# Attention operand rows loaded per term and per half batch straight from DRAM, and the last group's natural-layout stores moved into the distances block

A Trainium2 kernel in raw Bass, reviewed for correctness before it was run.

## The reference

~~~python
import numpy as np
import jax
import jax.numpy as jnp
def _softmax(x, axis=-1):
    return jax.nn.softmax(x, axis=axis)
def _gelu(x):
    return jax.nn.gelu(x, approximate=True)
def _silu(x):
    return jax.nn.silu(x)
def _sigmoid(x):
    return jax.nn.sigmoid(x)
def _layernorm(x, axis=-1, eps=1e-05):
    m = jnp.mean(x, axis=axis, keepdims=True)
    v = jnp.var(x, axis=axis, keepdims=True)
    return (x - m) / jnp.sqrt(v + eps)
def _scatter_add(tgt, idx, src, axis=0):
    return tgt.at[idx].add(src)
def _segment_sum(src, seg, n):
    return jax.ops.segment_sum(src, seg, n)
kernel_name = 'mk_adaln_d1_jaxref_r4_66d669'
def setup_inputs(seed: int=0):
    np.random.seed(seed)
    _w = jnp.asarray
    def _L0_attn_setup():
        import jax, jax.numpy as jnp
        import numpy as np
        H = 16
        E = 256
        D = E // H
        M = 256
        EPS = 1e-12
        key = jax.random.key(seed)
        ks = jax.random.split(key, 12)
        s = 0.02
        B, S = (8, 256)
        return {'hidden_states': jax.random.normal(ks[0], (B, S, E), jnp.float32), 'Wq': jax.random.normal(ks[1], (E, E), jnp.float32) * s, 'bq': jnp.zeros((E,), jnp.float32), 'Wk': jax.random.normal(ks[2], (E, E), jnp.float32) * s, 'bk': jnp.zeros((E,), jnp.float32), 'Wv': jax.random.normal(ks[3], (E, E), jnp.float32) * s, 'bv': jnp.zeros((E,), jnp.float32), 'dist_emb': jax.random.normal(ks[4], (2 * M - 1, D), jnp.float32) * s, 'Wo': jax.random.normal(ks[5], (E, E), jnp.float32) * s, 'bo': jnp.zeros((E,), jnp.float32), 'ln_gamma': jnp.ones((E,), jnp.float32), 'ln_beta': jnp.zeros((E,), jnp.float32)}
    _L0_attn_in = _L0_attn_setup()
    def _L0_ffn_setup():
        import jax, jax.numpy as jnp
        import numpy as np
        B, T, D_IN, D_OUT = (4, 512, 256, 256)
        N_EXPERTS, N_ACTIVE = (8, 2)
        key = jax.random.key(seed)
        k1, k2, k3, k4, k5 = jax.random.split(key, 5)
        s_in = 1.0 / np.sqrt(D_IN)
        x = jax.random.normal(k1, (B, T, D_IN), dtype=jnp.float32)
        w_router = jax.random.uniform(k2, (N_EXPERTS, D_IN), jnp.float32, -s_in, s_in)
        b_router = jax.random.uniform(k3, (N_EXPERTS,), jnp.float32, -s_in, s_in)
        w_experts = jax.random.uniform(k4, (N_EXPERTS, D_OUT, D_IN), jnp.float32, -s_in, s_in)
        b_experts = jax.random.uniform(k5, (N_EXPERTS, D_OUT), jnp.float32, -s_in, s_in)
        return {'x': x, 'w_router': w_router, 'b_router': b_router, 'w_experts': w_experts, 'b_experts': b_experts}
    _L0_ffn_in = _L0_ffn_setup()
    _L0_c = _w((lambda *s: np.random.randn(*s).astype(np.float32) * 0.05)(16, 256))
    _L0_wmod = _w((lambda *s: np.random.randn(*s).astype(np.float32) * 0.05)(256, 6 * 256) * 256 ** (-0.5))
    _d = {'L0_attn_hidden_states': _L0_attn_in['hidden_states'], 'L0_attn_Wq': _L0_attn_in['Wq'], 'L0_attn_bq': _L0_attn_in['bq'], 'L0_attn_Wk': _L0_attn_in['Wk'], 'L0_attn_bk': _L0_attn_in['bk'], 'L0_attn_Wv': _L0_attn_in['Wv'], 'L0_attn_bv': _L0_attn_in['bv'], 'L0_attn_dist_emb': _L0_attn_in['dist_emb'], 'L0_attn_Wo': _L0_attn_in['Wo'], 'L0_attn_bo': _L0_attn_in['bo'], 'L0_attn_ln_gamma': _L0_attn_in['ln_gamma'], 'L0_attn_ln_beta': _L0_attn_in['ln_beta'], 'L0_ffn_w_router': _L0_ffn_in['w_router'], 'L0_ffn_b_router': _L0_ffn_in['b_router'], 'L0_ffn_w_experts': _L0_ffn_in['w_experts'], 'L0_ffn_b_experts': _L0_ffn_in['b_experts'], 'L0_c': _L0_c, 'L0_wmod': _L0_wmod}
    _x0 = _d['L0_attn_hidden_states']
    _d['L0_attn_hidden_states'] = jax.random.normal(jax.random.fold_in(jax.random.key(seed), 1), (16, 512, 256), dtype=_x0.dtype)
    del _x0
    return _d
def reference(L0_attn_hidden_states, L0_attn_Wq, L0_attn_bq, L0_attn_Wk, L0_attn_bk, L0_attn_Wv, L0_attn_bv, L0_attn_dist_emb, L0_attn_Wo, L0_attn_bo, L0_attn_ln_gamma, L0_attn_ln_beta, L0_ffn_w_router, L0_ffn_b_router, L0_ffn_w_experts, L0_ffn_b_experts, L0_c, L0_wmod):
    def _L0_attn_ref(hidden_states, Wq, bq, Wk, bk, Wv, bv, dist_emb, Wo, bo, ln_gamma, ln_beta):
        import jax, jax.numpy as jnp
        import numpy as np
        H = 16
        E = 256
        D = E // H
        M = 256
        EPS = 1e-12
        B, S, _ = hidden_states.shape
        def heads(x):
            return x.reshape(B, S, H, D).transpose(0, 2, 1, 3)
        q = heads(hidden_states @ Wq + bq)
        k = heads(hidden_states @ Wk + bk)
        v = heads(hidden_states @ Wv + bv)
        scores = jnp.einsum('bhqd,bhkd->bhqk', q, k)
        pos_l = jnp.arange(S)[:, None]
        pos_r = jnp.arange(S)[None, :]
        dist_idx = pos_l - pos_r + M - 1
        pos_emb = dist_emb[dist_idx]
        rel_q = jnp.einsum('bhld,lrd->bhlr', q, pos_emb)
        rel_k = jnp.einsum('bhrd,lrd->bhlr', k, pos_emb)
        scores = (scores + rel_q + rel_k) / jnp.sqrt(jnp.asarray(D, scores.dtype))
        probs = jax.nn.softmax(scores, axis=-1)
        ctx = jnp.einsum('bhqk,bhkd->bhqd', probs, v)
        ctx = ctx.transpose(0, 2, 1, 3).reshape(B, S, E)
        h = ctx @ Wo + bo + hidden_states
        mu = jnp.mean(h, axis=-1, keepdims=True)
        var = jnp.mean(jnp.square(h - mu), axis=-1, keepdims=True)
        out = (h - mu) * jax.lax.rsqrt(var + EPS) * ln_gamma + ln_beta
        return out
    def _L0_ffn_ref(x, w_router, b_router, w_experts, b_experts):
        import jax, jax.numpy as jnp
        import numpy as np
        B, T, D_IN, D_OUT = (4, 512, 256, 256)
        N_EXPERTS, N_ACTIVE = (8, 2)
        gamma = jax.nn.softmax(jnp.einsum('btd,ed->bte', x, w_router) + b_router, axis=-1)
        _, expert_ids = jax.lax.top_k(gamma, N_ACTIVE)
        mask = (expert_ids[..., None] == jnp.arange(N_EXPERTS)).any(axis=-2)
        y_all = jnp.einsum('btd,eod->bteo', x, w_experts) + b_experts
        y = jnp.einsum('bte,bteo->bto', mask.astype(x.dtype), y_all)
        return y
    x = L0_attn_hidden_states
    mod = (_silu(L0_c) @ L0_wmod).reshape(L0_c.shape[0], 6, 1, -1)
    sa, ca, ga, sb, cb, gb = (mod[:, 0], mod[:, 1], mod[:, 2], mod[:, 3], mod[:, 4], mod[:, 5])
    ga = (2 * (ga >= 0) - 1) * jnp.maximum(jnp.abs(ga), 0.25)
    gb = (2 * (gb >= 0) - 1) * jnp.maximum(jnp.abs(gb), 0.25)
    h = _layernorm(x, axis=-1) * (1 + ca) + sa
    x = x + ga * _L0_attn_ref(h, L0_attn_Wq, L0_attn_bq, L0_attn_Wk, L0_attn_bk, L0_attn_Wv, L0_attn_bv, L0_attn_dist_emb, L0_attn_Wo, L0_attn_bo, L0_attn_ln_gamma, L0_attn_ln_beta)
    h = _layernorm(x, axis=-1) * (1 + cb) + sb
    x = x + gb * _L0_ffn_ref(h, L0_ffn_w_router, L0_ffn_b_router, L0_ffn_w_experts, L0_ffn_b_experts)
    return x
_drawn_inputs = setup_inputs
def setup_inputs(seed=0):
    import zlib
    import numpy as np
    out = dict(_drawn_inputs(seed))
    spreads = {'L0_attn_bq': (0.0, 0.8),
     'L0_attn_bk': (0.0, 2.0),
     'L0_attn_bv': (0.0, 0.38),
     'L0_attn_bo': (0.0, 0.308),
     'L0_attn_ln_gamma': (1.0, 0.2),
     'L0_attn_ln_beta': (0.0, 0.1)}
    factors = {'L0_attn_Wq': 8.0,
     'L0_attn_Wk': 8.0,
     'L0_attn_Wv': 7.136,
     'L0_attn_dist_emb': 8.0,
     'L0_attn_Wo': 3.45,
     'L0_ffn_b_experts': 4.674}
    for name, (base, spread) in spreads.items():
        noise = np.random.default_rng([zlib.crc32(name.encode()), seed]).standard_normal(out[name].shape)
        drawn = base * np.exp(spread * noise) if base else spread * noise
        out[name] = jnp.asarray(drawn.astype(out[name].dtype))
    for name, factor in factors.items():
        out[name] = (out[name] * factor).astype(out[name].dtype)
    return out
~~~

## The kernel before

This version passed the check below.

Parts that the change does not touch are left out, as marked.

~~~python
from contextlib import ExitStack
import concourse.bass as bass
from concourse import mybir
F32 = mybir.dt.float32
BF16 = mybir.dt.bfloat16
U32 = mybir.dt.uint32
ALU = mybir.AluOpType
ACT = mybir.ActivationFunctionType
P = 128
NB, S, E = 16, 512, 256
H = 16
D = E // H
M = 256
KC = E // P
TT = S // P
NE = 8
EPS_LN = 1e-5
EPS_ATTN = 1e-12
A_PARTS = (0, 1, 2, 0, 1, 0)
B_PARTS = (0, 0, 0, 1, 1, 2)
ROWS = len(A_PARTS) * D
D_B_PARTS = (0, 0, 1, 1, 2, 0)
LOADED = ((0, 0, 2 * D), (5 * D, 2 * D, D))
COPIED = ((2 * D, 0, 2 * D), (4 * D, 0, D))
SD = 3 * D
LOADS = 16 * len(LOADED)
GB = P // H
EARLY = 12
NG = NB // GB
CW = 64
NC = S // CW
TB = 128
NT = S // TB
TAB = 2 * S
WIN = 2 * TB
RPITCH = NT * TB * TB + 1024
NQ = 4
QW = TB // NQ
SA, CA1, GAG, GAB, SB, CB1, GB_ = range(7)
NMOD = 7
def later(engine, semaphore, value):
    if isinstance(value, int) and value <= 0:
        return
    engine.wait_ge(semaphore, value)
def rows_of(parts):
    runs, at = [], 0
    while at < len(parts):
# ... lines 48 to 53 left out
A_RUNS, B_RUNS = rows_of(A_PARTS), rows_of(B_PARTS)
T_PAIR = 2 * D
T_Q_LOADED, T_Q_COPY = ((0, 0, T_PAIR), (4 * D, 2 * D, D), (5 * D, 0, D)), T_PAIR
T_K_LOADED, T_K_COPY = ((0, 0, T_PAIR), (2 * D, 2 * D, D), (3 * D, 0, D)), 2 * T_PAIR
def modulation(nc, ins, mod_d, tab_d):
    ctx = ExitStack()
    with ctx:
        def sb(name, shape, dt=F32):
            return ctx.enter_context(nc.sbuf_tensor(name, shape, dt))
        def sem(name):
            return ctx.enter_context(nc.semaphore(name))
# ... lines 65 to 83 left out
        pm = ctx.enter_context(nc.psum_tensor("m_psum", [NB, 3, 512], F32))
# ... lines 85 to 94 left out
        with nc.Block() as block:
            @block.sync
            def _(sp):
# ... lines 98 to 103 left out
                for row, part in enumerate(D_B_PARTS):
                    sp.dma_start(tab_d[row * D:(row + 1) * D, :], parts[:, part, :]).then_inc(stored, 16)
                sp.wait_ge(mod_done, 1)
                sp.dma_start(mod_d[:, :, :], mod[:]).then_inc(stored, 16)
                sp.wait_ge(stored, 16 * (len(D_B_PARTS) + 1))
            @block.scalar
            def _(act_e):
# ... lines 111 to 121 left out
            def _(dve):
                done = [0, 0]
                def then(instruction):
                    done[0] += 1
                    instruction.then_inc(step, 1)
                    dve.wait_ge(step, done[0])
                def then_t(instruction):
                    done[1] += 1
                    instruction.then_inc(t_step, 1)
                    dve.wait_ge(t_step, done[1])
                dve.wait_ge(exp_done, 1)
                then(nc.vector.tensor_scalar_add(den[:], en[:], 1.0))
# ... lines 134 to 141 left out
                then_t(nc.vector.tensor_copy(parts[:, 1, :], res[:]))
                nc.vector.tensor_tensor(parts[:, 2, :], res[:], parts[:, 1, :], ALU.subtract).then_inc(table_done, 1)
                dve.wait_ge(mod_product, 1)
                m6 = pm[:, :, :].rearrange("b n (a f) -> b (n a) f", a=2)
# ... lines 146 to 167 left out
def projections(nc, ins, mod_d, tab_d, h_d, n_d, rows_d, v_d, nat, n_stored, early, nb=NB):
    tab, k_early, tab_loaded, k_loaded, k_copied = early
    ctx = ExitStack()
    with ctx:
        def sb(name, shape, dt=F32):
            return ctx.enter_context(nc.sbuf_tensor(name, shape, dt))
        def ps(name, shape, dt=F32):
            return ctx.enter_context(nc.psum_tensor(name, shape, dt))
        def sem(name):
            return ctx.enter_context(nc.semaphore(name))
# ... lines 178 to 236 left out
        with nc.Block() as block:
            @block.sync
            def _(sp):
# ... lines 240 to 243 left out
                sp.dma_start(bv[:], ins["bv"].partition_broadcast(P)).then_inc(w_loaded, 16)
                def store_nat(g, i):
                    to = n_d[i][g].rearrange("r (p t) n -> p r (t n)", t=TT)
                    for s in range(3):
                        out, value = n_out(6 * (GB * g + GB - 1) + 3 * i + s)
                        sp.wait_ge(out, value)
                        sp.dma_start(to[:, s * D:(s + 1) * D, :],
                                     nat[:, i, s * D:(s + 1) * D].rearrange("p r t n -> p r (t n)")
                                     ).then_inc(n_stored[i][s], 16)
                def load_early():
                    sp.dma_start(tab[:], tab_d[:, :]).then_inc(tab_loaded, 16)
                    for s in range(3):
                        sp.wait_ge(n_stored[1][s], 16)
                    for c in range(2):
                        for row, first, rows in LOADED:
                            sp.dma_start(k_early[row:row + rows, c].rearrange("r l n -> r (l n)"),
                                         n_d[1][0, first:first + rows, c * QW:(c + 1) * QW, :].rearrange("r l n -> r (l n)")
                                         ).then_inc(k_loaded[c], 16)
                def store_rows(b, i):
                    u = b % 2
                    for s in range(3):
                        sp.wait_ge(part_done[s], 2 * b + i + 1)
                    to = rows_d[i][b].rearrange("(c r) h w -> c (r h) w", c=3 * KC).rearrange("c p w -> p c w")
                    sp.dma_start(to, part[:, u, i].rearrange("p s c w -> p (s c) w")).then_inc(rows_stored[u][i], 16)
                for b in range(nb):
                    u = b % 2
                    sp.wait_ge(h_done, b + 1)
                    sp.dma_start(h_v[b], h[:, u]).then_inc(h_stored[u], 16)
                    if b:
                        store_rows(b - 1, 1)
                    if b and b % GB == 0:
                        store_nat(b // GB - 1, 1)
                    sp.wait_ge(vs_done, b + 1)
                    sp.dma_start(v_d[b], vs[:, u].rearrange("p h t d -> p (h t d)")).then_inc(v_stored[u], 16)
                    store_rows(b, 0)
                    if b == nb - 1:
                        store_rows(b, 1)
                    if b % GB == GB - 1:
                        store_nat(b // GB, 0)
                    if b == EARLY:
                        load_early()
                store_nat(NG - 1, 1)
                for u in range(2):
                    sp.wait_ge(h_stored[u], 16 * (nb // 2))
                    sp.wait_ge(v_stored[u], 16 * (nb // 2))
                    for i in range(2):
                        sp.wait_ge(rows_stored[u][i], 16 * (nb // 2))
            @block.gpsimd
            def _(pool):
                def load(b):
                    u = b % 2
                    later(pool, h_done, b - 1)
                    pool.dma_start(x[:, u], x_v[b]).then_inc(x_loaded[u], 16)
                    pool.dma_start(md[:, u], mod_d[b, SA:CA1 + 1, :].partition_broadcast(P)).then_inc(x_loaded[u], 16)
                load(0)
                load(1)
                nc.gpsimd.memset(ident[:], 0.0).then_inc(ident_zero, 1)
                pool.wait_ge(ident_zero, 1)
                nc.gpsimd.affine_select(out=ident[:], in_=ident[:], compare_op=ALU.not_equal, fill=1.0,
                                        base=0, pattern=[[-1, P]], channel_multiplier=1).then_inc(ident_step, 1)
                pool.wait_ge(ident_step, 1)
                nc.gpsimd.tensor_copy(identb[:], ident[:]).then_inc(ident_done, 1)
                for b in range(nb):
                    u = b % 2
# ... lines 308 to 326 left out
            def _(pe):
# ... lines 328 to 338 left out
                def make_qk(b, i, c):
# ... lines 340 to 347 left out
                    if c == KC - 1:
                        last.then_inc(qk_done, 1)
                def make_v(b, half):
                    u = b % 2
                    for t in range(2 * half, 2 * half + 2):
# ... lines 353 to 391 left out
            def _(act):
# ... lines 393 to 414 left out
                def empty_parts(b, i, s):
# ... lines 416 to 418 left out
                    to, src = nat_of(b, m)
                    nc.scalar.activation(to, src, ACT.Copy).then_inc(n_out_act, 1)
                take_root(0)
                take_root(1)
# ... lines 423 to 441 left out
            def _(dve):
                dve.wait_ge(w_loaded, 96)
                NSTEP = 7
                def counted(b, done):
                    count = [done]
                    def then(instruction):
# ... lines 448 to 497 left out
                def empty_parts(b, i):
# ... lines 499 to 501 left out
                    to, src = nat_of(b, m)
                    nc.vector.tensor_copy(to, src).then_inc(n_out_dve, 1)
                for b in range(2):
                    take_stats(b)
# ... lines 506 to 520 left out
def distances(nc, n_d, r_d, nat, n_stored, early, ng=NG):
    tab, k_early, tab_loaded, k_loaded, k_copied = early
    ctx = ExitStack()
    with ctx:
        def sb(name, shape, dt=F32):
            return ctx.enter_context(nc.sbuf_tensor(name, shape, dt))
        def sem(name):
            return ctx.enter_context(nc.semaphore(name))
        UNIT = 1024
        QL = UNIT // TB
        KR = UNIT // TB
        NU = TB * TB // UNIT
        LEAD = 4
        NP = 8
        UQ = NU // NQ
        COPIES = len(COPIED)
        flat = nat.rearrange("p i r t n -> p (i r t n)")
        BLOCK = QW * P
# ... lines 539 to 544 left out
        pq = [ctx.enter_context(nc.psum_tensor(f"d_pq{u}", [P, QL, TB], F32)) for u in range(2)]
        pk = [ctx.enter_context(nc.psum_tensor(f"d_pk{u}", [P, KR, TB], F32)) for u in range(2)]
# ... lines 547 to 554 left out
        NTILE = len(tiles)
# ... lines 556 to 562 left out
        with nc.Block() as block:
            @block.gpsimd
            def _(pool):
                def copy(x, loaded, copied, turn):
                    pool.wait_ge(loaded, LOADS * turn)
                    for n, (row, source, rows) in enumerate(COPIED):
                        nc.gpsimd.tensor_copy(x[row:row + rows].rearrange("r l n -> r (l n)").bitcast(F32),
                                              x[source:source + rows].rearrange("r l n -> r (l n)").bitcast(F32)
                                              ).then_inc(copied, 1)
                        pool.wait_ge(copied, COPIES * (turn - 1) + n + 1)
                def copy_q(i, c):
                    copy(q[c], q_loaded[c], q_copied[c], q_turn[i])
# ... lines 575 to 590 left out
            def _(pe):
                def q_unit(i, n):
                    c = n // UQ
                    if n % UQ == 0:
                        pe.wait_ge(q_copied[c], COPIES * q_turn[i])
                    later(pe, q_added, NU * i + n - 1)
                    for a in range(QL):
# ... lines 598 to 601 left out
                def k_unit(i, n):
                    u = n // UQ
                    if n % UQ == 0 and new_k[i]:
                        pe.wait_ge(k_copied[u], COPIES * k_turn[i])
                    later(pe, k_out, NU * i + n - 1)
                    for a in range(KR):
# ... lines 608 to 622 left out
            def _(act):
                def load(x, source, loaded):
                    for row, first, rows in LOADED:
                        act.dma_start(x[row:row + rows].rearrange("r l n -> r (l n)"),
                                      source[first:first + rows].rearrange("r l n -> r (l n)")).then_inc(loaded, 16)
                def load_q(i, c):
                    g, rc, lc = tiles[i]
                    at = lc * TB + c * QW
                    later(act, q_units, NU * (i - 1) + UQ * (c + 1))
                    for s in range(3):
                        act.wait_ge(n_stored[0][s], 16 * (g + 1))
                    load(q[c], n_d[0][g, :, at:at + QW, :], q_loaded[c])
                def load_k(i, c):
# ... lines 636 to 638 left out
                    for s in range(3):
                        act.wait_ge(n_stored[1][s], 16 * (g + 1))
                    load(k[c], n_d[1][g, :, at:at + QW, :], k_loaded[c])
                def fill(i, n):
                    act.wait_ge(k_units, NU * i + n + 1)
                    if n == 0:
                        if i == 1:
                            for part in range(2):
                                for s in range(3):
                                    act.wait_ge(n_stored[part][s], 16 * NG)
                        later(act, r_stored[i % 2], 16 * NP * (i // 2))
                    nc.scalar.activation(r[i % 2][:, :, n * KR:(n + 1) * KR], pk[n % 2][:].rearrange("p r l -> p l r"),
# ... lines 651 to 654 left out
                for i in range(NTILE):
                    for n in range(NU):
                        fill(i, n)
                        if i == 0 and n % 2 == 1 and n // 2 in range(3, NQ + 2):
                            if n == 7:
                                for s in range(3):
                                    act.wait_ge(n_stored[0][s], 16 * NG)
                            load_q(0, n // 2 - 2)
                        if n % UQ == 0 and i and new_q[i]:
                            load_q(i, n // UQ)
                        if n % UQ == UQ - 1 and i + 1 < NTILE and new_k[i + 1]:
                            load_k(i + 1, n // UQ)
            @block.vector
            def _(dve):
                for i in range(NTILE):
                    dve.wait_ge(k_out, NU * (i + 1))
                    for n in range(NU):
                        dve.wait_ge(q_units, NU * i + n + 1)
                        part = r[i % 2][:, n * QL:(n + 1) * QL, :]
                        nc.vector.tensor_tensor(part, pq[n % 2][:], part, ALU.add).then_inc(q_added, 1)
            @block.sync
            def _(sp):
                UP = NU // NP
                PART = TB // NP
                for i, (g, rc, lc) in enumerate(tiles):
                    for p in range(NP):
                        sp.wait_ge(q_added, NU * i + UP * (p + 1))
                        at = lc * TB * TB + p * PART * TB
                        sp.dma_start(r_d[g][rc, :, at:at + PART * TB],
                                     r[i % 2][:, p * PART:(p + 1) * PART, :].rearrange("n l r -> n (l r)")
                                     ).then_inc(r_stored[i % 2], 16)
                for u in range(2):
                    sp.wait_ge(r_stored[u], 16 * NP * NTILE // 2)
def attention(nc, rows_d, v_d, r_d, cT_d, nb=NB):
    ctx = ExitStack()
    with ctx:
        def sb(name, shape, dt=F32):
            return ctx.enter_context(nc.sbuf_tensor(name, shape, dt))
        def ps(name, shape):
            return ctx.enter_context(nc.psum_tensor(name, shape, F32))
        def sem(name):
            return ctx.enter_context(nc.semaphore(name))
        GH = 4
        CT = P // GH
        U = 2 * GH
        RR = 6
        RING = 2
        SLOTS = 2 * H
        NH, NGR = nb * H, nb * H // GH
        BG = H // GH
        GT = GH * TT
        ident = sb("t_ident", [P, P])
        qa = sb("t_qa", [ROWS, 1, SLOTS, S], BF16)
        kb = sb("t_kb", [ROWS, 1, SLOTS, S], BF16)
        vv = sb("t_v", [P, 2, GH, TT, D])
        vx = sb("t_vx", [P, 2, GH, TT, 2, D])
# ... lines 711 to 713 left out
        eT = sb("t_eT", [P, 2, GH, TT, TT, P])
        CS = 3
        cs = sb("t_cs", [P, CS, S])
        inv = sb("t_inv", [P, TT, GH])
        wide = sb("t_wide", [P, GT, CT])
        tiny = sb("t_tiny", [P, 8])
        p_s = [ps(f"t_ps{i}", [P, S]) for i in range(2)]
        p_t = [ps(f"t_pt{i}", [P, 2, TT, P]) for i in range(2)]
        p_c = ps("t_pc", [P, S])
        p_i = ps("t_pi", [P, S])
        ident_zero = sem("t_ident_zero")
        ident_done = sem("t_ident_done")
        batch_loaded = sem("t_batch_loaded")
        BATCH = 16 * (len(T_Q_LOADED) + len(T_K_LOADED))
        COPIES = (10, 11, 12, 14)
        batch_copied = sem("t_batch_copied")
        v_loaded = [sem(f"t_v_loaded{i}") for i in range(2)]
        v_copied = sem("t_v_copied")
        r_loaded = [sem(f"t_r_loaded{i}") for i in range(RR)]
        HEAD = 16 * NT
        scored = sem("t_scored")
        added = sem("t_added")
        pool_sub = sem("t_pool_sub")
        act_sub = sem("t_act_sub")
        turned = sem("t_turned")
        exped = sem("t_exped")
        weighed = sem("t_weighed")
        emptied = sem("t_emptied")
        summed = sem("t_summed")
        inverted = sem("t_inverted")
        widened = sem("t_widened")
        spread = sem("t_spread")
        scaled = sem("t_scaled")
        ctx_stored = [sem(f"t_ctx_stored{i}") for i in range(CS)]
        STORE = 16 * GH
        def rounds(engine, step_of, heads_after):
            for step in range(2):
                for j in range(U):
                    step_of(step, j)
            for step in range(2, NH // U):
                for j in range(U):
                    step_of(step, j)
            for j in range(heads_after):
                step_of(NH // U, j)
        with nc.Block() as block:
            @block.gpsimd
            def _(pool):
                nc.gpsimd.memset(vx[:], 1.0).then_inc(ident_zero, 1)
                nc.gpsimd.memset(ident[:], 0.0).then_inc(ident_zero, 1)
                pool.wait_ge(ident_zero, 2)
                nc.gpsimd.affine_select(out=ident[:], in_=ident[:], compare_op=ALU.not_equal, fill=1.0,
                                        base=0, pattern=[[-1, P]], channel_multiplier=1).then_inc(ident_done, 1)
                def subtract(n, j, t):
                    pool.wait_ge(added, TT * n + t + 1)
                    nc.gpsimd.tensor_scalar(neg[:, j % RING, t, :], neg[:, j % RING, t, :],
                                            low[:, j % RING, t:t + 1], None, ALU.subtract).then_inc(pool_sub, 1)
                def copy_v(step, k):
                    G = 2 * step + k
                    pool.wait_ge(v_loaded[k], 16 * (step + 1))
                    later(pool, weighed, TT * (G - 1))
                    nc.gpsimd.tensor_copy(vx[:, k, :, :, 0, :], vv[:, k]).then_inc(v_copied, 1)
                def widen(G):
                    pool.wait_ge(inverted, G + 1)
                    later(pool, spread, G)
                    nc.gpsimd.tensor_copy(wide[:], inv[:].rearrange("p t j -> p (t j)").unsqueeze(2)
                                          .to_broadcast([P, GT, CT])).then_inc(widened, 1)
                def head(step, j):
                    n = U * step + j
                    fixed = isinstance(n, int)
                    if not fixed or n < NH:
                        for t in range(2):
                            subtract(n, j, t)
                    if j % GH == 1 and (not fixed or 2 * GH <= n):
                        widen(2 * step + j // GH - 2)
                    if j % GH == 1 and (not fixed or n < NH):
                        copy_v(step, j // GH)
                def copy_rows(b, i, subtracted):
                    heads = slice(b % 2 * H + GH * i, b % 2 * H + GH * (i + 1))
                    pool.wait_ge(batch_loaded, BATCH * (b + 1))
                    later(pool, pool_sub, subtracted)
                    nc.gpsimd.tensor_copy(
                        qa[T_Q_COPY:T_Q_COPY + T_PAIR, 0, heads, :].rearrange("r h w -> r (h w)").bitcast(F32),
                        qa[0:T_PAIR, 0, heads, :].rearrange("r h w -> r (h w)").bitcast(F32)).then_inc(batch_copied, 1)
                    pool.wait_ge(batch_copied, 2 * (BG * b + i) + 1)
                    nc.gpsimd.tensor_copy(
                        kb[T_K_COPY:T_K_COPY + T_PAIR, :, heads, :].rearrange("r c h w -> r c (h w)").bitcast(F32),
                        kb[0:T_PAIR, :, heads, :].rearrange("r c h w -> r c (h w)").bitcast(F32)).then_inc(batch_copied, 1)
                    pool.wait_ge(batch_copied, 2 * (BG * b + i) + 2)
                pool.wait_ge(ident_done, 1)
                for i in range(BG):
                    copy_rows(0, i, 0)
                for n in range(NH + GH + 2):
                    head(n // U, n % U)
                    b, j = n // H + 1, n % H
                    if b < nb and j in COPIES:
                        copy_rows(b, COPIES.index(j), 2 * (n + 1))
            @block.sync
            def _(sp):
                def load_r(g, n, j):
                    later(sp, added, TT * (n - RR + 1))
                    for c in range(NT):
                        src = r_d[g][c, n - g * P, 0:NT * TB * TB].rearrange("(p x) -> p x", x=TT * TB)
                        sp.dma_start(r[:, n % RR, c].rearrange("p t r -> p (t r)"), src).then_inc(r_loaded[n % RR], 16)
                def load_v(b, k):
                    G = BG * b + k
                    later(sp, v_copied, G - 1)
                    sp.dma_start(vv[:, k % 2].rearrange("p h t d -> p (h t d)"),
                                 v_d[b, :, k * GH:(k + 1) * GH].rearrange("p h t d -> p (h t d)")
                                 ).then_inc(v_loaded[k % 2], 16)
                def store(b, k):
                    sp.wait_ge(scaled, BG * b + k + 1)
                    G = BG * b + k
                    for j in range(GH):
                        row = (GH * k + j) * D
                        sp.dma_start(cT_d[b, row:row + D, :], cs[j * CT:j * CT + D, G % CS, :]
                                     ).then_inc(ctx_stored[G % CS], 16)
                def batch(g, pair, u):
                    b = 2 * pair + u
                    for j in range(H):
                        load_r(g, H * b + j, j)
                        k = j // GH
                        if j % GH == 0:
                            load_v(b, k)
                        if j % GH == 1 and BG * b + k >= 4:
                            store(b + (k - 4) // BG, (k - 4) % BG)
                for g in range(NG):
                    first, last = g * GB // 2, (g + 1) * GB // 2 - 1
                    for u in range(2):
                        batch(g, first, u)
                    for pair in range(first + 1, last):
                        for u in range(2):
                            batch(g, pair, u)
                    for u in range(2):
                        batch(g, last, u)
                for k in range(BG - 4, BG):
                    store(nb - 1, k)
                for i in range(CS):
                    sp.wait_ge(ctx_stored[i], STORE * ((NGR - 1 - i) // CS + 1))
            @block.tensor
            def _(pe):
                pe.wait_ge(ident_done, 1)
                def score(n, j, t):
                    later(pe, added, TT * n + t - 1)
                    lhs = qa[:, 0, n % SLOTS, :].rearrange("r (p t) -> r t p", t=TT)[:, t, :]
                    nc.tensor.matmul(p_s[t % 2][:], lhs, kb[:, :, n % SLOTS, :],
                                     start=True, stop=True).then_inc(scored, 1)
                def turn(n, j, t):
                    if t < 2:
                        pe.wait_ge(pool_sub, 2 * n + t + 1)
                    else:
                        pe.wait_ge(act_sub, 2 * n + t - 1)
# ... lines 865 to 887 left out
                def widen(G):
                    pe.wait_ge(widened, G + 1)
                    for t in range(TT):
                        last = nc.tensor.transpose(p_i[:, t * P:(t + 1) * P],
                                                   wide[:, t * GH:(t + 1) * GH, :].rearrange("p j w -> p (j w)"), ident[:])
                    last.then_inc(spread, 1)
                def head(step, j):
                    n = U * step + j
                    fixed = isinstance(n, int)
                    for t in range(TT):
                        k = TT * j + t
                        nxt = n + (t + 1) // TT
                        if not fixed or nxt < NH:
                            score(nxt, j + (t + 1) // TT, (t + 1) % TT)
                        if not fixed or 1 <= n <= NH:
                            turn(n - 1, j - 1, t)
                        G = 2 * step + k // GT - 1
                        if k % GT in (6, 14) and 0 <= G < NGR:
                            for c in range(2):
                                weigh(G, (k // GT - 1) % 2, (k % GT - 6) // 4 + c)
                        G = 2 * step + k // GT - 2
                        if k % GT == 4 and (not fixed or 0 <= G < NGR):
                            sums(G)
                        if k % GT == 9 and (not fixed or 0 <= G < NGR):
                            widen(G)
                pe.wait_ge(batch_copied, 2)
                score(0, 0, 0)
                def batch(b, last=False):
                    for s in range(H // U):
                        for j in range(U):
                            if j % GH == GH - 1 and not (last and s == H // U - 1 and j == U - 1):
                                pe.wait_ge(batch_copied, 2 * (BG * b + (U * s + j) // GH + 2))
                            head(H // U * b + s, j)
                batch(0)
                for b in range(1, nb - 1):
                    batch(b)
                batch(nb - 1, last=True)
                for j in range(GH + 3):
                    head(NH // U, j)
            @block.vector
            def _(dve):
                def add(n, j, t, step):
                    dve.wait_ge(scored, TT * n + t + 1)
                    if t == 0:
                        dve.wait_ge(r_loaded[n % RR], HEAD * (n // RR + 1))
# ... lines 933 to 946 left out
                def head(step, j):
                    n = U * step + j
                    fixed = isinstance(n, int)
                    for t in range(TT):
# ... lines 951 to 953 left out
                        G = 2 * step + k // GT - 2
# ... lines 955 to 960 left out
            def _(act):
                def subtract(n, j, t):
                    act.wait_ge(added, TT * n + t + 1)
                    nc.scalar.activation(neg[:, j % RING, t, :], neg[:, j % RING, t, :], ACT.Identity,
                                         bias=low[:, j % RING, t:t + 1], scale=-1.0).then_inc(act_sub, 1)
                def exp(n, j, half, G):
                    act.wait_ge(turned, TT * n + 2 * half + 2)
                    if j % GH == 0 and half == 0:
                        later(act, weighed, TT * (G - 1))
                    to = eT[:, j // GH % 2, j % GH, :, 2 * half:2 * half + 2, :].rearrange("p c t q -> p t c q")
                    nc.scalar.activation(to, p_t[half][:], ACT.Exp, scale=(1.0 if half else -1.0)).then_inc(exped, 1)
                def empty(G):
                    act.wait_ge(weighed, TT * (G + 1))
                    later(act, ctx_stored[G % CS], STORE * (G // CS))
                    nc.scalar.activation(cs[:, G % CS, :], p_c[:], ACT.Copy).then_inc(emptied, 1)
                def head(step, j):
                    n = U * step + j
                    fixed = isinstance(n, int)
                    if not fixed or n < NH:
                        subtract(n, j, 2)
                    if not fixed or 1 <= n <= NH:
                        exp(n - 1, (j - 1) % U, 1, 2 * step + (j - 1) // GH)
                    if not fixed or n < NH:
                        subtract(n, j, 3)
                        exp(n, j, 0, 2 * step + j // GH)
                    if j % GH == GH - 1 and (not fixed or 7 <= n):
                        empty(2 * step + j // GH - 1)
                pieces = [(qa, rows_d[0], run) for run in T_Q_LOADED] + [(kb, rows_d[1], run) for run in T_K_LOADED]
                def load(b, piece):
                    u = b % 2
                    tensor, src, (row, stored, rows) = pieces[piece]
                    act.dma_start(tensor[row:row + rows, 0, u * H:(u + 1) * H, :].rearrange("r h w -> r (h w)"),
                                  src[b, stored:stored + rows].rearrange("r h w -> r (h w)")).then_inc(batch_loaded, 16)
                def batch(b, last=False):
                    for s in range(H // U):
                        for j in range(U):
                            head(H // U * b + s, j)
                            for piece in range(len(pieces)):
                                if 3 * piece // 2 == U * s + j and not last:
                                    if piece == 0:
                                        later(act, scored, TT * H * b)
                                    load(b + 1, piece)
                for piece in range(len(pieces)):
                    load(0, piece)
                batch(0)
                for b in range(1, nb - 1):
                    batch(b)
                batch(nb - 1, last=True)
                for j in range(GH):
                    head(NH // U, j)
def experts(nc, ins, mod_d, h_d, cT_d, out, nb=NB):
    ctx = ExitStack()
    with ctx:
        def sb(name, shape, dt=F32):
            return ctx.enter_context(nc.sbuf_tensor(name, shape, dt))
        def ps(name, shape):
            return ctx.enter_context(nc.psum_tensor(name, shape, F32))
        def sem(name):
            return ctx.enter_context(nc.semaphore(name))
        EP = NE // 2
        NV = EP - 1
        SEG = 32
        BR = 3 * SEG
# ... lines 1024 to 1082 left out
        NW = 16 * 4
# ... lines 1084 to 1108 left out
        NY = 4
# ... lines 1110 to 1115 left out
        with nc.Block() as block:
            @block.sync
            def _(sp):
                def load(b):
                    u = b % 2
                    later(sp, attn_done, b - 1)
# ... lines 1122 to 1141 left out
            def _(pool):
                nc.gpsimd.memset(ident[:], 0.0).then_inc(ident_zero, 1)
                nc.gpsimd.memset(be[:], 0.0).then_inc(be_zero, 1)
                nc.gpsimd.memset(mask3[:], 0.0).then_inc(mask_zero, 1)
                pool.wait_ge(ident_zero, 1)
                nc.gpsimd.affine_select(out=ident[:], in_=ident[:], compare_op=ALU.not_equal, fill=1.0,
                                        base=0, pattern=[[-1, P]], channel_multiplier=1).then_inc(ident_step, 1)
                pool.wait_ge(ident_step, 1)
                nc.gpsimd.tensor_copy(identb[:], ident[:]).then_inc(ident_done, 1)
                pool.wait_ge(bo_loaded, 16)
                def sums(b):
# ... lines 1153 to 1162 left out
                def finish(b, t):
# ... lines 1164 to 1167 left out
                    if t == 0:
                        pool.wait_ge(gb_loaded[u], 16 * (b // 2 + 1))
                        later(pool, y_stored[u], 16 * (b // 2))
                    nc.gpsimd.tensor_tensor(y[:, u, t, :], even[:, u, t, :], odd[:, u, t, :], ALU.add).then_inc(y_step, 1)
                    for i in range(2):
                        pool.wait_ge(y_step, NY * tile + i + 1)
                        nc.gpsimd.tensor_tensor(y[:, u, t, :], y[:, u, t, :], last_two[:, u, t, i, :], ALU.add
                                                ).then_inc(y_step, 1)
                    pool.wait_ge(y_step, NY * tile + 3)
                    nc.gpsimd.tensor_tensor(y[:, u, t, :], y[:, u, t, :], gb[:, u, :], ALU.mult).then_inc(y_step, 1)
                    pool.wait_ge(y_step, NY * (tile + 1))
                    nc.gpsimd.tensor_tensor(y[:, u, t, :], y[:, u, t, :], x1[:, u, t, :], ALU.add).then_inc(y_done, 1)
                def store(b):
                    u = b % 2
# ... lines 1182 to 1199 left out
            def _(pe):
# ... lines 1201 to 1231 left out
                def biases(b):
# ... lines 1233 to 1236 left out
                    last.then_inc(bias_done, 1)
                def expert(b, t, first, last_n):
                    u = b % 2
                    for n in range(first, last_n):
# ... lines 1241 to 1327 left out
            def _(dve):
                NSTEP = 8
# ... lines 1330 to 1332 left out
                def split_biases():
# ... lines 1334 to 1342 left out
                    for s in range(3):
                        rows = slice(s * SEG, (s + 1) * SEG)
                        nc.vector.tensor_copy(bias[rows, :], be_part[rows, s]).then_inc(be_done, 1)
                def normalise(src, factor, term, dst, eps, b, i, free, between=lambda: None):
                    count = [0]
                    def then(instruction):
# ... lines 1349 to 1387 left out
                def route(b):
# ... lines 1389 to 1409 left out
                    nc.vector.tensor_copy(mask3[:, u, :, :, 0:NE], mask[:, u].unsqueeze(2).to_broadcast([P, TT, 3, NE])
                                          ).then_inc(mask_done, 1)
                def combine(b, t, first=0, last_n=NV):
                    u, tile = b % 2, TT * b + t
                    if t == 0 and first == 0:
# ... lines 1415 to 1448 left out
def program(nc, ins, out):
    def scratch(name, shape, dt=F32):
        return nc.dram_tensor(name, shape, dt, kind="Internal").ap()
# ... lines 1452 to 1460 left out
    with ExitStack() as ctx:
        nat = ctx.enter_context(nc.sbuf_tensor("ad_nat", [P, 2, SD, TT, P], BF16))[:]
        tab = ctx.enter_context(nc.sbuf_tensor("ad_tab", [ROWS, TAB], BF16))
        k_early = ctx.enter_context(nc.sbuf_tensor("ad_k", [ROWS, 2, QW, P], BF16))[:]
        def sem(name):
            return ctx.enter_context(nc.semaphore(name))
# ... lines 1467 to 1475 left out
def kernel(**inputs):
# ... lines 1477 to 1495 left out
    for name, array in arrays.items():
        array = np.ascontiguousarray(array)
        maps["in_" + name] = array
        ins[name] = nc.dram_tensor("in_" + name, array.shape, mybir.dt.from_np(array.dtype), kind="ExternalInput").ap()
    out = nc.dram_tensor("out_x", (NB, S, E), F32, kind="ExternalOutput").ap()
# ... lines 1501 to 1503 left out
~~~

## The change

The attention stage stops building the repeated rows of its split-bf16 operands with GpSimd copies. It loads all six part pairs directly from DRAM instead, each spread over every sixth partition, in half batches counted by two semaphores. The sync queue issues the loads for the next batch between its loads of `r`, and TensorE waits only for the half it is about to score. The stores of the last group's `nat` rows move from the end of the projections block to the start of the distances block.

~~~diff
--- before.py
+++ after.py
@@ -277,13 +277,12 @@
                     sp.dma_start(v_d[b], vs[:, u].rearrange("p h t d -> p (h t d)")).then_inc(v_stored[u], 16)
                     store_rows(b, 0)
                     if b == nb - 1:
                         store_rows(b, 1)
-                    if b % GB == GB - 1:
-                        store_nat(b // GB, 0)
+                    if b == GB - 1:
+                        store_nat(0, 0)
                     if b == EARLY:
                         load_early()
-                store_nat(NG - 1, 1)
                 for u in range(2):
                     sp.wait_ge(h_stored[u], 16 * (nb // 2))
                     sp.wait_ge(v_stored[u], 16 * (nb // 2))
                     for i in range(2):
@@ -675,8 +674,14 @@
             @block.sync
             def _(sp):
                 UP = NU // NP
                 PART = TB // NP
+                for x in range(2):
+                    to = n_d[x][NG - 1].rearrange("r (p t) n -> p r (t n)", t=TT)
+                    for s in range(3):
+                        sp.dma_start(to[:, s * D:(s + 1) * D, :],
+                                     nat[:, x, s * D:(s + 1) * D].rearrange("p r t n -> p r (t n)")
+                                     ).then_inc(n_stored[x][s], 16)
                 for i, (g, rc, lc) in enumerate(tiles):
                     for p in range(NP):
                         sp.wait_ge(q_added, NU * i + UP * (p + 1))
                         at = lc * TB * TB + p * PART * TB
@@ -722,12 +727,12 @@
         p_c = ps("t_pc", [P, S])
         p_i = ps("t_pi", [P, S])
         ident_zero = sem("t_ident_zero")
         ident_done = sem("t_ident_done")
-        batch_loaded = sem("t_batch_loaded")
-        BATCH = 16 * (len(T_Q_LOADED) + len(T_K_LOADED))
-        COPIES = (10, 11, 12, 14)
-        batch_copied = sem("t_batch_copied")
+        batch_loaded = [sem(f"t_batch_loaded{i}") for i in range(2)]
+        NPAIR = len(A_PARTS)
+        HALF = 16 * 2 * NPAIR
+        AHEAD = 6
         v_loaded = [sem(f"t_v_loaded{i}") for i in range(2)]
         v_copied = sem("t_v_copied")
         r_loaded = [sem(f"t_r_loaded{i}") for i in range(RR)]
         HEAD = 16 * NT
@@ -745,8 +750,15 @@
         spread = sem("t_spread")
         scaled = sem("t_scaled")
         ctx_stored = [sem(f"t_ctx_stored{i}") for i in range(CS)]
         STORE = 16 * GH
+        def load_rows(engine, b, half, pair, x):
+            tensor, parts = ((qa, A_PARTS), (kb, B_PARTS))[x]
+            first = H // 2 * half
+            at = b % 2 * H + first
+            engine.dma_start(tensor[pair:ROWS:NPAIR, 0, at:at + H // 2, :].rearrange("d h w -> d (h w)"),
+                             rows_d[x][b, parts[pair] * D:(parts[pair] + 1) * D, first:first + H // 2
+                                       ].rearrange("d h w -> d (h w)")).then_inc(batch_loaded[half], 16)
         def rounds(engine, step_of, heads_after):
             for step in range(2):
                 for j in range(U):
                     step_of(step, j)
@@ -786,28 +798,11 @@
                     if j % GH == 1 and (not fixed or 2 * GH <= n):
                         widen(2 * step + j // GH - 2)
                     if j % GH == 1 and (not fixed or n < NH):
                         copy_v(step, j // GH)
-                def copy_rows(b, i, subtracted):
-                    heads = slice(b % 2 * H + GH * i, b % 2 * H + GH * (i + 1))
-                    pool.wait_ge(batch_loaded, BATCH * (b + 1))
-                    later(pool, pool_sub, subtracted)
-                    nc.gpsimd.tensor_copy(
-                        qa[T_Q_COPY:T_Q_COPY + T_PAIR, 0, heads, :].rearrange("r h w -> r (h w)").bitcast(F32),
-                        qa[0:T_PAIR, 0, heads, :].rearrange("r h w -> r (h w)").bitcast(F32)).then_inc(batch_copied, 1)
-                    pool.wait_ge(batch_copied, 2 * (BG * b + i) + 1)
-                    nc.gpsimd.tensor_copy(
-                        kb[T_K_COPY:T_K_COPY + T_PAIR, :, heads, :].rearrange("r c h w -> r c (h w)").bitcast(F32),
-                        kb[0:T_PAIR, :, heads, :].rearrange("r c h w -> r c (h w)").bitcast(F32)).then_inc(batch_copied, 1)
-                    pool.wait_ge(batch_copied, 2 * (BG * b + i) + 2)
                 pool.wait_ge(ident_done, 1)
-                for i in range(BG):
-                    copy_rows(0, i, 0)
                 for n in range(NH + GH + 2):
                     head(n // U, n % U)
-                    b, j = n // H + 1, n % H
-                    if b < nb and j in COPIES:
-                        copy_rows(b, COPIES.index(j), 2 * (n + 1))
             @block.sync
             def _(sp):
                 def load_r(g, n, j):
                     later(sp, added, TT * (n - RR + 1))
@@ -833,8 +828,14 @@
                         load_r(g, H * b + j, j)
                         k = j // GH
                         if j % GH == 0:
                             load_v(b, k)
+                        done, step = divmod(H * b + j - AHEAD, H)
+                        if 0 <= done < nb - 1 and step < 2 * NPAIR:
+                            if step == 0:
+                                later(sp, scored, TT * H * done)
+                            for x in range(2):
+                                load_rows(sp, done + 1, step // NPAIR, step % NPAIR, x)
                         if j % GH == 1 and BG * b + k >= 4:
                             store(b + (k - 4) // BG, (k - 4) % BG)
                 for g in range(NG):
                     first, last = g * GB // 2, (g + 1) * GB // 2 - 1
@@ -909,15 +910,15 @@
                         if k % GT == 4 and (not fixed or 0 <= G < NGR):
                             sums(G)
                         if k % GT == 9 and (not fixed or 0 <= G < NGR):
                             widen(G)
-                pe.wait_ge(batch_copied, 2)
+                pe.wait_ge(batch_loaded[0], HALF)
                 score(0, 0, 0)
                 def batch(b, last=False):
                     for s in range(H // U):
                         for j in range(U):
-                            if j % GH == GH - 1 and not (last and s == H // U - 1 and j == U - 1):
-                                pe.wait_ge(batch_copied, 2 * (BG * b + (U * s + j) // GH + 2))
+                            if j == U - 1 and not (last and s == H // U - 1):
+                                pe.wait_ge(batch_loaded[1 - s], HALF * (b + 1 + s))
                             head(H // U * b + s, j)
                 batch(0)
                 for b in range(1, nb - 1):
                     batch(b)
@@ -984,29 +985,20 @@
                         subtract(n, j, 3)
                         exp(n, j, 0, 2 * step + j // GH)
                     if j % GH == GH - 1 and (not fixed or 7 <= n):
                         empty(2 * step + j // GH - 1)
-                pieces = [(qa, rows_d[0], run) for run in T_Q_LOADED] + [(kb, rows_d[1], run) for run in T_K_LOADED]
-                def load(b, piece):
-                    u = b % 2
-                    tensor, src, (row, stored, rows) = pieces[piece]
-                    act.dma_start(tensor[row:row + rows, 0, u * H:(u + 1) * H, :].rearrange("r h w -> r (h w)"),
-                                  src[b, stored:stored + rows].rearrange("r h w -> r (h w)")).then_inc(batch_loaded, 16)
-                def batch(b, last=False):
+                def batch(b):
                     for s in range(H // U):
                         for j in range(U):
                             head(H // U * b + s, j)
-                            for piece in range(len(pieces)):
-                                if 3 * piece // 2 == U * s + j and not last:
-                                    if piece == 0:
-                                        later(act, scored, TT * H * b)
-                                    load(b + 1, piece)
-                for piece in range(len(pieces)):
-                    load(0, piece)
+                for half in range(2):
+                    for pair in range(NPAIR):
+                        for x in range(2):
+                            load_rows(act, 0, half, pair, x)
                 batch(0)
                 for b in range(1, nb - 1):
                     batch(b)
-                batch(nb - 1, last=True)
+                batch(nb - 1)
                 for j in range(GH):
                     head(NH // U, j)
 def experts(nc, ins, mod_d, h_d, cT_d, out, nb=NB):
     ctx = ExitStack()
~~~

## The check

The check is the build for the chip, then a run in the instruction-level simulator with its race detector on. The run must end, and the outputs must be finite and agree with the reference within bounds. The ways it can end:

A. it passes
B. a data race: two accesses to the same memory (SBUF, PSUM or DRAM) that nothing orders, a PSUM bank conflict among them
C. a semaphore race: a wait that different increments can meet, or an increment or clear that is not ordered with a wait and can change what the wait sees
D. deadlock or hang: instructions wait on each other for ever, whether the build finds the cycle, the simulator stops, or the run times out
E. NaN or inf turns up in an output or on the way
F. wrong values: finite, but they differ from the reference by more than the check allows
G. a read of memory that was never written or still holds another tile's data, or an access out of bounds
H. the build refuses the kernel: no space, an operand or instruction that the hardware rules do not allow, or a check of the builder such as low-precision accumulation
I. the chip stops the program with an error

## The review, before the run

**Row layout.** `tensor[pair:ROWS:NPAIR, ...]` selects 16 partitions for each of six pairs, which covers all 96 rows. `qa` and `kb` use the same row `6*d + pair`. The old orders were q = (0,1,0,1,2,0) and k = (0,1,2,0,0,1). They contain the same six pairs as `A_PARTS`/`B_PARTS`, so the contraction is unchanged. Source slices are (16, 8, 512) bf16 and match the destination. A partition step of six in dim 0 is unusual, but these are DMAs, not compute operands. The six pairs write disjoint partitions.

**Moved stores.** The distances block issues the group 1 stores with no `n_out` wait, so they rest on the boundary between blocks. SBUF reuse between blocks already rests on it. Any reuse of `nat` storage still has the waits for `16 * NG` before `load_q(0, 1)` and before `fill(1, 0)`. Readers of group 1 wait for `16 * (g + 1)`. The six stores wait on nothing, so they add no cycle. For the waits at 16, group 0's stores must finish before `nat` is refilled, which precedes group 1's stores.

**Slot reuse in `qa`/`kb`.** Batch `done+1` overwrites the slots of batch `done-1`. `later(sp, scored, TT * H * done)` covers every matmul that read them, for both halves.

**Counts.** Each half gets 12 DMAs of 16, so `HALF` = 192. With s=0, TensorE waits for `batch_loaded[1] >= 192*(b+1)`. With s=1, it waits for `batch_loaded[0] >= 192*(b+2)`. Each wait precedes the head whose last step scores the next half. The final loads are issued at n = 241 of 255, so none is missing.

**Progress.** At n = 16b+11 the sync queue needs only heads up to 16b+5 added, while TensorE first needs the next half 0 before head 16b+15. No cycle is visible.

**Semaphore reuse, half 0.** The next increments of `batch_loaded[0]` start at n = 16·done+6. By then `load_r` has waited for `added >= 4*(16·done+1)`. Scoring head 16·done comes after TensorE's previous wait on that semaphore, so the order is closed.

**Semaphore reuse, half 1.** This is the place that deserves the least trust. Take done = 0.
- ACT issues batch 0's twelve half 1 loads at the start.
- With `AHEAD = 6`, step 6 falls at n = 12. There the sync queue issues batch 1's pair 0 for `qa` and `kb` on the same `batch_loaded[1]`.
- Its pacing is `later(sp, added, TT * (n - RR + 1))`, which is `added >= 28`, so heads 0 to 6 are added.
- The last of those scores, (6,3), is issued in TensorE's head 6 at t=2.
- TensorE's `pe.wait_ge(batch_loaded[1], 192)` stands before head 7, later in its program.
- The first instruction after that wait is `score(7, 1)`, which itself needs `added >= 28`. Reaching 28 therefore cannot prove that the wait has passed.
- `load_v(0, 3)` needs `v_copied >= 2`, which comes from GpSimd's step 5 and proves nothing more.

So 32 increments from the sync queue are unordered with a wait for 192 that is meant to count ACT's 192. For example, 160 from batch 0 plus 32 from batch 1 also meets it. The Trainium skill's page on DMA bandwidth and descriptors warns of this when two DMAs in flight share one semaphore.

At n = 13 the pacing becomes `added >= 32`, which does follow the wait, so only the first pair of each half 1 is exposed. The pattern repeats for every `done`. The old single `batch_loaded` was ordered through `batch_copied` and `scored`.

In simulated time the old loads have very likely landed long before, so values should be right. A detector that reasons about order should still report it.

**Numerics.** The products are the same and their summation order changes only inside one matmul, so no visible drift is expected.

Chances: A 18%, B 5%, C 67%, D 2%, E 1%, F 2%, G 1%, H 3%, I 1%.

Forecast: C

## The result

The version failed with a semaphore race.

~~~text
SemaphoreRace: SP (I-18266) increments semaphore 174:t_batch_loaded1 from 192 to 208 and is not ordered after PE (I-20487)'s wait for it >= 192, which can be met by Activation (I-34531) (incremented it to 16), Activation (I-34532) (incremented it to 32), Activation (I-34533) (incremented it to 48), Activation (I-34534) (incremented it to 64), Activation (I-34535) (incremented it to 80), Activation (I-34536) (incremented it to 96), Activation (I-34537) (incremented it to 112), Activation (I-34538) (incremented it to 128), Activation (I-34539) (incremented it to 144), Activation (I-34540) (incremented it to 160), Activation (I-34541) (incremented it to 176), Activation (I-34542) (incremented it to 192) and also by Activation (I-34532) (incremented it to 32), Activation (I-34533) (incremented it to 48), Activation (I-34534) (incremented it to 64), Activation (I-34535) (incremented it to 80), Activation (I-34536) (incremented it to 96), Activation (I-34537) (incremented it to 112), Activation (I-34538) (incremented it to 128), Activation (I-34539) (incremented it to 144), Activation (I-34540) (incremented it to 160), Activation (I-34541) (incremented it to 176), Activation (I-34542) (incremented it to 192) and this update: on hardware the wait may pass after either.
~~~

## The repair

A later version passed the same check. Against the failing version:

~~~diff
--- before.py
+++ after.py
@@ -46,21 +46,18 @@
     runs, at = [], 0
     while at < len(parts):
         n = 1
         while at + n < len(parts) and parts[at + n] == parts[at] + n:
             n += 1
         runs.append((at * D, parts[at] * D, n * D))
         at += n
     return runs
 A_RUNS, B_RUNS = rows_of(A_PARTS), rows_of(B_PARTS)
-T_PAIR = 2 * D
-T_Q_LOADED, T_Q_COPY = ((0, 0, T_PAIR), (4 * D, 2 * D, D), (5 * D, 0, D)), T_PAIR
-T_K_LOADED, T_K_COPY = ((0, 0, T_PAIR), (2 * D, 2 * D, D), (3 * D, 0, D)), 2 * T_PAIR
 def modulation(nc, ins, mod_d, tab_d):
     ctx = ExitStack()
     with ctx:
         def sb(name, shape, dt=F32):
             return ctx.enter_context(nc.sbuf_tensor(name, shape, dt))
         def sem(name):
             return ctx.enter_context(nc.semaphore(name))
         cT = sb("m_cT", [P, KC, NB])
         en = sb("m_en", [P, KC, NB])
@@ -722,19 +719,19 @@
         inv = sb("t_inv", [P, TT, GH])
         wide = sb("t_wide", [P, GT, CT])
         tiny = sb("t_tiny", [P, 8])
         p_s = [ps(f"t_ps{i}", [P, S]) for i in range(2)]
         p_t = [ps(f"t_pt{i}", [P, 2, TT, P]) for i in range(2)]
         p_c = ps("t_pc", [P, S])
         p_i = ps("t_pi", [P, S])
         ident_zero = sem("t_ident_zero")
         ident_done = sem("t_ident_done")
-        batch_loaded = [sem(f"t_batch_loaded{i}") for i in range(2)]
+        batch_loaded = [[sem(f"t_batch_loaded{u}_{half}") for half in range(2)] for u in range(2)]
         NPAIR = len(A_PARTS)
         HALF = 16 * 2 * NPAIR
         AHEAD = 6
         v_loaded = [sem(f"t_v_loaded{i}") for i in range(2)]
         v_copied = sem("t_v_copied")
         r_loaded = [sem(f"t_r_loaded{i}") for i in range(RR)]
         HEAD = 16 * NT
         scored = sem("t_scored")
         added = sem("t_added")
@@ -751,19 +748,19 @@
         scaled = sem("t_scaled")
         ctx_stored = [sem(f"t_ctx_stored{i}") for i in range(CS)]
         STORE = 16 * GH
         def load_rows(engine, b, half, pair, x):
             tensor, parts = ((qa, A_PARTS), (kb, B_PARTS))[x]
             first = H // 2 * half
             at = b % 2 * H + first
             engine.dma_start(tensor[pair:ROWS:NPAIR, 0, at:at + H // 2, :].rearrange("d h w -> d (h w)"),
                              rows_d[x][b, parts[pair] * D:(parts[pair] + 1) * D, first:first + H // 2
-                                       ].rearrange("d h w -> d (h w)")).then_inc(batch_loaded[half], 16)
+                                       ].rearrange("d h w -> d (h w)")).then_inc(batch_loaded[b % 2][half], 16)
         def rounds(engine, step_of, heads_after):
             for step in range(2):
                 for j in range(U):
                     step_of(step, j)
             for step in range(2, NH // U):
                 for j in range(U):
                     step_of(step, j)
             for j in range(heads_after):
                 step_of(NH // U, j)
@@ -905,25 +902,25 @@
                         G = 2 * step + k // GT - 1
                         if k % GT in (6, 14) and 0 <= G < NGR:
                             for c in range(2):
                                 weigh(G, (k // GT - 1) % 2, (k % GT - 6) // 4 + c)
                         G = 2 * step + k // GT - 2
                         if k % GT == 4 and (not fixed or 0 <= G < NGR):
                             sums(G)
                         if k % GT == 9 and (not fixed or 0 <= G < NGR):
                             widen(G)
-                pe.wait_ge(batch_loaded[0], HALF)
+                pe.wait_ge(batch_loaded[0][0], HALF)
                 score(0, 0, 0)
                 def batch(b, last=False):
                     for s in range(H // U):
                         for j in range(U):
                             if j == U - 1 and not (last and s == H // U - 1):
-                                pe.wait_ge(batch_loaded[1 - s], HALF * (b + 1 + s))
+                                pe.wait_ge(batch_loaded[(b + s) % 2][1 - s], HALF * ((b + s) // 2 + 1))
                             head(H // U * b + s, j)
                 batch(0)
                 for b in range(1, nb - 1):
                     batch(b)
                 batch(nb - 1, last=True)
                 for j in range(GH + 3):
                     head(NH // U, j)
             @block.vector
             def _(dve):
~~~

## Which parts matter

Each of these was run through the same check:

- only the part of the repair at lines 55 to 57 (from `T_PAIR = 2 * D`) of the failing version: failed with a semaphore race, as before
- the repair without its part at lines 55 to 57 (from `T_PAIR = 2 * D`) of the failing version: passed the check

## Why

**The fault.** `load_rows` counts every load of one half on one semaphore, whatever the batch: `.then_inc(batch_loaded[half], 16)`. Two queues feed `batch_loaded[1]`. ACT issues batch 0's twelve half 1 loads before its first head, and the sync queue issues those of batch 1 and later. Nothing orders the first of the sync queue's loads after TensorE's wait for batch 0.

**The sync side.** `done, step = divmod(H * b + j - AHEAD, H)` with `AHEAD = 6` gives `done` 0 and `step` 6 at n = 12, which is half 1, pair 0.
- The `scored` guard stands only at `step == 0`, and for `done` 0 its value is 0, so `later` skips it.
- `load_r` stands earlier in the same trip. Its `later(sp, added, TT * (n - RR + 1))` requires 4 · 7 = 28.
- `load_v(0, 3)` requires `v_copied >= 2`, which GpSimd reaches in its head 5.

**The TensorE side.** `pe.wait_ge(batch_loaded[1 - s], HALF * (b + 1 + s))` with b = 0, s = 0, j = 7 is a wait for 192 on `batch_loaded[1]`, placed before head 7.
- The 28 adds cover heads 0 to 6.
- The last score they need, (6, 3), is issued in TensorE's head 6 at t = 2, before the wait.
- `score(7, 1)`, the first score after the wait, itself waits for `added >= 28`.

So `added >= 28` does not show that TensorE has passed the wait.

**The message.** Twelve increments of 16 from ACT make 192. In the simulated run all twelve had landed, and the sync queue's first increment went "from 192 to 208". Eleven of ACT's increments plus this one also make 192, which is the second set the tool lists. The wait therefore does not show which loads have landed.

At n = 13 the pacing becomes `added >= 32`. That needs (7, 1) to (7, 3), which come after the wait. Only pair 0 is exposed, two DMAs worth 32, and by the same arithmetic for every `done`. The tool printed one report. The later trips are counted from the code.

**The repair.** `batch_loaded` becomes four semaphores, indexed by batch parity and half. `load_rows` increments `batch_loaded[b % 2][half]`. TensorE waits on `batch_loaded[(b + s) % 2][1 - s]` for `HALF * ((b + s) // 2 + 1)`.
- Batch 1's increments now go to a semaphore that batch 0's wait does not read.
- A semaphore is used again two batches later. Those loads come after `later(sp, scored, TT * H * done)` with `done` = b + 1, so all of batch b has been scored.
- Scoring all of batch b includes scores that TensorE issues after both of batch b's waits.

This is a cure. Each wait can be met only by the loads it stands for, together with older ones already waited for.

**What has nothing to do with it.** Removing `T_PAIR` and the two tuples at lines 55 to 57 deletes names left over from the old copies. That part alone failed with the same kind of race, and the repair without it passed. The declaration, the increment and the two waits were not run separately. They share the new shape of the list and have to change together.

**Not settled.** Two smaller repairs are not run. One is to set `AHEAD = 7`, which moves the first half 1 load to n = 13. The other is to hold that load on a later `added` or `scored` count. Since the repaired version keeps the moved `nat` stores and the partition step of six and passes, neither is a fault under this check.

## On a chip

Harm on a chip is possible, because the Trainium skill's page on DMA bandwidth and descriptors says a wait can pass early when two DMAs in flight share one semaphore, and reports stale reads on trn2 from exactly that. TensorE could then score head 8 or later from `qa` or `kb` rows that have not landed. By the code the older loads are issued long before the newer ones, so the harmful timing looks unlikely, and no run on a chip is shown.

## The review in hindsight

The review named the right letter, semaphore, queue and load. The deciding step was to set the sync queue's `added >= 28` at n = 12 against TensorE's program order: (6, 3) comes before the wait, and `score(7, 1)` after it needs the same 28. It then found that `added >= 32` at n = 13 closes the order, which limits the fault to pair 0.

It treated the two halves separately and cleared half 0 with its own count, and, for the semaphores, did not take the `scored` guard at `step == 0` as covering both; for slot reuse it rightly did. It also said that the old loads would very likely have landed in simulated time, which agrees with the tool's "from 192 to 208". No real flaw shows up against the result.

## What to carry to other kernels

When a prefetch shares a counting semaphore with the batch before it and that batch may still be in flight, find the last wait on that semaphore that counts the older batch and prove that the first new increment comes after it. A pacing wait proves this only if its count needs an instruction that the waiting engine issues after the wait; a count that can be met before the wait does not prove it. Check every half or piece separately, since one guard at the start may order slot reuse for all of them and the semaphore only for some. One semaphore per slot in flight, as in the repair and as the skill advises, moves the question to the reuse of the slot, which still has to be checked, and the wait still has to be for the full count of the slot's loads.
